# A change to a kernel

A Trainium2 kernel in raw Bass. Each change is traced through the code before it is run; then its result is given, and at the end why.

## The inputs

From the reference program:

~~~python
kernel_name = 'mk_dlrm_tower_d1_rec_r8_c0af91'
~~~

The reference program's inputs, by name, type and shape:

~~~text
dense_ctx: float32 [1024, 16]
ids: int32 [1024, 39]
tbl_0: float32 [1000, 16]
tbl_1: float32 [12500, 16]
tbl_2: float32 [1250, 16]
tbl_3: float32 [12500, 16]
tbl_4: float32 [12500, 16]
tbl_5: float32 [125000, 16]
tbl_6: float32 [1250, 16]
tbl_7: float32 [1000, 16]
tbl_8: float32 [1000, 16]
tbl_9: float32 [1250, 16]
tbl_10: float32 [12500, 16]
tbl_11: float32 [1000, 16]
tbl_12: float32 [125000, 16]
tbl_13: float32 [1000, 16]
tbl_14: float32 [12500, 16]
tbl_15: float32 [1000, 16]
tbl_16: float32 [12500, 16]
tbl_17: float32 [12500, 16]
tbl_18: float32 [12500, 16]
tbl_19: float32 [1000, 16]
tbl_20: float32 [125000, 16]
tbl_21: float32 [1250, 16]
tbl_22: float32 [12500, 16]
tbl_23: float32 [12500, 16]
tbl_24: float32 [125000, 16]
tbl_25: float32 [1250, 16]
tbl_26: float32 [12500, 16]
tbl_27: float32 [12500, 16]
tbl_28: float32 [125000, 16]
tbl_29: float32 [125000, 16]
tbl_30: float32 [12500, 16]
tbl_31: float32 [1000, 16]
tbl_32: float32 [1250, 16]
tbl_33: float32 [1250, 16]
tbl_34: float32 [12500, 16]
tbl_35: float32 [12500, 16]
tbl_36: float32 [12500, 16]
tbl_37: float32 [1250, 16]
tbl_38: float32 [12500, 16]
W_top1: float32 [272, 512]
b_top1: float32 [512]
W_top2: float32 [512, 256]
b_top2: float32 [256]
W_top3: float32 [256, 1]
L0_rec_W1: float32 [128, 39, 39]
L0_rec_b1: float32 [128]
L0_rec_W2: float32 [128, 128, 39]
L0_rec_b2: float32 [128]
~~~

## The kernel

This version passes the check below.

~~~python
from contextlib import ExitStack
import numpy as np
import concourse.bass as bass
from concourse import mybir
F32 = mybir.dt.float32
F32R = mybir.dt.float32r
I32 = mybir.dt.int32
ALU = mybir.AluOpType
ACT = mybir.ActivationFunctionType
AX = mybir.AxisListType
P = 128
B, M, D = 1024, 39, 16
S = 128
NCTX, N1, N2 = 16, 512, 256
DC = 4
CH = DC * P
TILES = B // P
CPT = D // DC
CHUNKS = TILES * CPT
CTS = CHUNKS * DC
KP = 3
EARLY = 32
ROW = D * P
Z_GROUPS = (range(0, 1), range(1, 4), range(4, 7))
NF = 7
NK = M // 2 + 1
F_ROWS = [M * min(KP, NK - KP * t) for t in range(NF)]
MB = 4
NB = -(-M // MB)
BANK_M = [range(MB * k, min(MB * k + MB, M)) for k in range(NB)]
A_BANKS = (0, 2, 4, 6, 8)
V_BANKS = tuple(k for k in range(NB) if k not in A_BANKS)
NA, NV = len(A_BANKS), len(V_BANKS)
V_BEFORE = [sum(len(BANK_M[k]) for k in V_BANKS[:i]) for i in range(NV + 1)]
VM = V_BEFORE[NV]
GB = DC * NB
MAKE_AT = (1, 4, 7, 10, 13, 16, 19)
CONTRACT_AT = (7, 10, 13, 16, 19, 22, 25)
X1_AT = 27
X1L_AT = 31
P1_AT = 34
P1_FOLD_AT = 38
LIFT_AT = (10, 15)
LIFT_COPY_AT = (12, 17)
REP_AT = 26
MERGE_AT = (22, 27, 29)
FOLD_AT = 36
BATCHES = (range(0, 4), range(4, 7))
BATCH_IN = (17, 29)
MLP_AT = (2, 4, 9, 14, 19, 24, 30, 36)
MLP_UNITS = (1, 3, 3, 3, 3, 4, 4, 2)
MLP_STEPS = len(MLP_AT)
RING = 5
P_RING = 3
E_SLOTS = 3
def pair_weights(w1):
    w1 = np.asarray(w1)
    ahead = np.zeros((P, NF, S), w1.dtype)
    back = np.zeros((P, NF, S), w1.dtype)
    for t in range(NF):
        for k in range(KP * t, min(KP * t + KP, NK)):
            for h in range(M):
                p = (k - KP * t) * M + h
                ahead[p, t] = w1[:, h, (h + k) % M]
                if k:
                    back[p, t] = w1[:, (h + k) % M, h]
    return ahead, back
def build(nc, dram, tables, out):
    with ExitStack() as ctx:
        def sb(name, shape, dt=F32):
            return ctx.enter_context(nc.sbuf_tensor(name, shape, dt))
        def ps(name, shape, dt=F32):
            return ctx.enter_context(nc.psum_tensor(name, shape, dt))
        def sem(name):
            return ctx.enter_context(nc.semaphore(name))
        w2h = sb("w2h", [P, M * S], F32R)
        w2l = sb("w2l", [P, M * S], F32R)
        w1 = sb("w1", [P, NF, S])
        wt1 = sb("wt1", [P, 3, N1])
        wt2 = sb("wt2", [P, N1 // P, N2])
        wt3 = sb("wt3", [P, N2 // P])
        bias1 = sb("bias1", [P, 1])
        b2_row = sb("b2_row", [P, S])
        biast1 = sb("biast1", [P, N1 // P])
        biast2 = sb("biast2", [P, N2 // P])
        ident_f = sb("ident_f", [P, P])
        ctx_t = sb("ctx_t", [P, B])
        idx = sb("idx", [P, TILES, M], I32)
        emb = sb("emb", [P, E_SLOTS, M * D])
        e_t = sb("e_t", [P, 5, P])
        z = sb("z", [P, 2, NF + 1, CH])
        x1h = sb("x1h", [P, 2, CH], F32R)
        x1l = sb("x1l", [P, 2, CH], F32R)
        p1acc = sb("p1acc", [P, CH])
        prod = sb("prod", [P, P_RING, NA, CH])
        tree = sb("tree", [P, 2, NA * 2 * S])
        a_sum = sb("a_sum", [P, 2, DC, S])
        acc = sb("acc", [P, 2, 2, DC, S])
        t_sum = sb("t_sum", [P, DC, S])
        p2acc = sb("p2acc", [P, DC, S])
        p1 = sb("p1", [P, B])
        p2 = sb("p2", [P, 4, S])
        p2t = sb("p2t", [P, CH])
        h1 = sb("h1", [P, N1 // P, CH])
        h2 = sb("h2", [P, N2 // P, CH])
        y = sb("y", [1, B])
        w2_f = prod[:, :, :, :].rearrange("p r a n -> p (r a n)")[:, 0:M * S]
        w1_back = tree[:, :, :].rearrange("p r n -> p (r n)")[:, 0:NF * S]
        e_rep = ps("e_rep", [P, CH])
        l1_acc = ps("l1_acc", [P, CH])
        misc = ps("misc", [P, CH])
        bank = ps("bank", [P, RING, CH])
        tail1 = [e_rep[:, 0:P], l1_acc[:, 0:P], misc[:, 0:P], bank[:, 0, 0:P]]
        tail_t, tail3 = bank[:, 1, 0:P], bank[:, 1, 0:P]
        tail2 = [bank[:, 2, 0:P], bank[:, 3, 0:P]]
        back_stage = bank[:, 3:5, :].rearrange("p r n -> p (r n)")[:, 0:NF * S]
        e_rows = [nc.dram_tensor(f"e_rows{r}", ((M + NK - 1) * ROW,), F32) for r in range(2)]
        in_idx0, in_idx, in_ident = sem("in_idx0"), sem("in_idx"), sem("in_ident")
        in_w1, in_w2, in_small = sem("in_w1"), sem("in_w2"), sem("in_small")
        in_emb = [sem(f"in_emb{s}") for s in range(E_SLOTS)]
        out_done = sem("out_done")
        in_late = [sem(f"in_late{s}") for s in range(E_SLOTS)]
        in_rep = [sem(f"in_rep{r}") for r in range(2)]
        et_stored = [sem(f"et_stored{r}") for r in range(2)]
        in_z = [[sem(f"in_z{r}_{k}") for k in range(len(Z_GROUPS))] for r in range(2)]
        back_staged, w1_summed = sem("back_staged"), sem("w1_summed")
        w2h_cast, w2_staged, w2l_made = sem("w2h_cast"), sem("w2_staged"), sem("w2l_made")
        lifted, et_ready, rep_ready = sem("lifted"), sem("et_ready"), sem("rep_ready")
        f_made, f_used = sem("f_made"), sem("f_used")
        x1_relu, x1h_done, x1l_done, l1_free = sem("x1_relu"), sem("x1h_done"), sem("x1l_done"), sem("l1_free")
        p1_done = sem("p1_done")
        bank_ready, a_free, v_step = sem("bank_ready"), sem("a_free"), sem("v_step")
        in_sum = [sem(f"in_sum{r}") for r in range(2)]
        sum3, sum2, sum1, sum0 = sem("sum3"), sem("sum2"), sem("sum1"), sem("sum0")
        sum_first = sem("sum_first")
        merge_step, p2_done = sem("merge_step"), sem("p2_done")
        mlp_mm, mlp_act = sem("mlp_mm"), sem("mlp_act")
        tail_mm, tail_act = sem("tail_mm"), sem("tail_act")
        def wait(eng, s, value):
            if value > 0:
                eng.wait_ge(s, value)
        W2_PIECES = [(CH * k, min(CH * k + CH, M * S)) for k in range(NB)]
        def gathers_before(ct):
            return min((TILES - 1) * M, -(-M * (ct + 9) // 16))
        def wait_early(eng, tile):
            eng.wait_ge(in_emb[tile % E_SLOTS], 16 * EARLY * (tile // E_SLOTS + 1))
        def wait_late(eng, tile):
            eng.wait_ge(in_late[tile % E_SLOTS], 16 * (M - EARLY) * (tile // E_SLOTS + 1))
        def v_steps(ct, i):
            return ct * VM + V_BEFORE[i]
        def wait_bank_free(eng, n):
            ct, k = divmod(n - RING, NB)
            if n < RING:
                return
            if k in A_BANKS:
                eng.wait_ge(a_free, ct * NA + A_BANKS.index(k) + 1)
            else:
                eng.wait_ge(v_step, v_steps(ct, V_BANKS.index(k) + 1))
        block = ctx.enter_context(nc.Block())
        @block.sync
        def _(sp):
            sp.dma_start(idx[:, 0, :], dram["ids"][0:P, :]).then_inc(in_idx0, 16)
            sp.dma_start(ident_f[:, :], dram["ident"]).then_inc(in_ident, 16)
            sp.dma_start(w1_back, dram["w1_back"].rearrange("p t s -> p (t s)")).then_inc(in_w1, 16)
            sp.dma_start(w1[:, :, :], dram["w1_ahead"]).then_inc(in_w1, 16)
            sp.dma_start(idx[:, 1:, :], dram["ids"][P:, :].rearrange("(t p) f -> p t f", p=P)).then_inc(in_idx, 16)
            for g in range(3):
                a, b = 13 * g * S, 13 * (g + 1) * S
                sp.dma_start(w2_f[:, a:b], dram["w2"][:, a:b]).then_inc(in_w2, 16)
            sp.dma_start(bias1[:, :], dram["b1"]).then_inc(in_small, 16)
            sp.dma_start(b2_row[:, :], dram["b2"]).then_inc(in_small, 16)
            sp.dma_start(wt1[:, 0:2, :], dram["W_top1"][0:2 * S, :].rearrange("(k p) n -> p k n", p=P)
                         ).then_inc(in_small, 16)
            sp.dma_start(wt1[0:NCTX, 2, :], dram["W_top1"][2 * S:, :]).then_inc(in_small, 16)
            sp.dma_start(ctx_t[0:NCTX, :], dram["ctx_t"]).then_inc(in_small, 16)
            sp.dma_start(wt2[:, :, :], dram["W_top2"].rearrange("(k p) n -> p k n", p=P)).then_inc(in_small, 16)
            sp.dma_start(wt3[:, :], dram["W_top3"]).then_inc(in_small, 16)
            sp.dma_start(biast1[:, :], dram["b_top1"]).then_inc(in_small, 16)
            sp.dma_start(biast2[:, :], dram["b_top2"]).then_inc(in_small, 16)
            def rows_at(tile, f, ap):
                return bass.AP(tensor=e_rows[tile % 2], offset=f * ROW, ap=ap)
            def store_rows(tile):
                r = tile % 2
                if tile >= 2:
                    for k in range(len(Z_GROUPS)):
                        sp.wait_ge(in_z[1][k], 48 * 2 * (tile - 1))
                    sp.wait_ge(in_rep[1], 48 * 2 * (tile - 1))
                sp.wait_ge(et_ready, 2 * tile + 1)
                sp.dma_start(rows_at(tile, 0, [[P, P], [8 * ROW, 4], [1, P]]), e_t[:, 0:4, :]).then_inc(et_stored[r], 16)
                sp.dma_start(rows_at(tile, M, [[P, P], [8 * ROW, 2], [1, P]]), e_t[:, 0:2, :]).then_inc(et_stored[r], 16)
                sp.dma_start(rows_at(tile, M + 16, [[P, 48], [1, P]]), e_t[0:48, 2, :]).then_inc(et_stored[r], 16)
                sp.wait_ge(et_ready, 2 * tile + 2)
                sp.dma_start(rows_at(tile, 32, [[P, 112], [1, P]]), e_t[0:112, 4, :]).then_inc(et_stored[r], 16)
            def load_shifted(f):
                tile, q = divmod(f, CPT)
                r = f % 2
                sp.wait_ge(et_stored[tile % 2], 64 * (tile // 2 + 1))
                wait(sp, f_used, NF * (f - 1))
                wait(sp, rep_ready, f - 1)
                def piece(h, t, n):
                    return bass.AP(tensor=e_rows[tile % 2], offset=(KP * t + h) * ROW + q * CH,
                                   ap=[[ROW, M], [KP * ROW, n], [1, CH]])
                for h in range(KP):
                    first = bass.AP(tensor=e_rows[tile % 2], offset=q * CH, ap=[[ROW, M], [1, CH]])
                    sp.dma_start(z[h * M:(h + 1) * M, r, NF, :], first).then_inc(in_rep[r], 16)
                for k, ts in enumerate(Z_GROUPS):
                    for h in range(KP):
                        n = sum(KP * t + h < NK for t in ts)
                        sp.dma_start(z[h * M:(h + 1) * M, r, ts[0]:ts[0] + n, :], piece(h, ts[0], n)
                                     ).then_inc(in_z[r][k], 16)
            def store(i):
                a, b = BATCHES[i][0] * P, (BATCHES[i][-1] + 1) * P
                sp.wait_ge(mlp_act, MLP_STEPS * (i + 1))
                sp.dma_start(out[a:b, :].rearrange("n o -> o n"), y[0:1, a:b]).then_inc(out_done, 16)
            for f in range(CHUNKS):
                if f % CPT == 0:
                    store_rows(f // CPT)
                load_shifted(f)
                if f == BATCH_IN[0] + 5:
                    store(0)
            store(1)
            sp.wait_ge(tail_act, 8)
            sp.dma_start(out[B - P:, :].rearrange("n o -> o n"), y[0:1, B - P:]).then_inc(out_done, 16)
            sp.wait_ge(out_done, 16 * 3)
        @block.gpsimd
        def _(pool):
            def gather(n):
                tile, f = divmod(n, M)
                if f == 0 and tile == 0:
                    pool.wait_ge(in_idx0, 16)
                if f == 0 and tile == 1:
                    pool.wait_ge(in_idx, 16)
                if f == 0 and tile >= E_SLOTS:
                    last = (tile - E_SLOTS + 1) * CPT * DC
                    pool.wait_ge(v_step, v_steps(last, 0))
                    pool.wait_ge(a_free, last * NA)
                    pool.wait_ge(lifted, (tile - E_SLOTS + 1) * 2)
                nc.gpsimd.indirect_dma_start(
                    out=emb[:, tile % E_SLOTS, f * D:(f + 1) * D], out_offset=None, in_=tables[f],
                    in_offset=bass.IndirectOffsetOnAxis(ap=idx[:, tile, f:f + 1], axis=0),
                ).then_inc((in_emb if f < EARLY else in_late)[tile % E_SLOTS], 16)
            def products(ct):
                return prod[:, ct % P_RING, :, :].rearrange("p a n -> p (a n)")
            def add_by_transfer(ct):
                pool.wait_ge(a_free, (ct + 1) * NA)
                half = 2 * NA * S
                nc.gpsimd.dma_start(products(ct)[:, 0:half], products(ct)[:, half:2 * half], accum_op=ALU.add
                                    ).then_inc(in_sum[ct % 2], 16)
            def add_first(ct):
                half = 2 * NA * S
                pool.wait_ge(a_free, (ct + 1) * NA)
                nc.gpsimd.tensor_tensor(products(ct)[:, 0:half], products(ct)[:, 0:half], products(ct)[:, half:2 * half],
                                        ALU.add).then_inc(sum_first, 1)
            def add_quarters(ct):
                n = NA * S
                if ct < CTS - 1:
                    pool.wait_ge(in_sum[ct % 2], 16 * (ct // 2 + 1))
                else:
                    pool.wait_ge(sum_first, 1)
                wait(pool, sum0, ct - 1)
                if ct == 0:
                    pool.wait_ge(w1_summed, 1)
                nc.gpsimd.tensor_tensor(tree[:, ct % 2, 0:n], products(ct)[:, 0:n], products(ct)[:, n:2 * n], ALU.add
                                        ).then_inc(sum3, 1)
            def add_inner(ct):
                pool.wait_ge(sum3, ct + 1)
                t = tree[:, ct % 2, :]
                n = NA // 2 * S
                nc.gpsimd.tensor_tensor(t[:, 0:n], t[:, 0:n], t[:, n:2 * n], ALU.add).then_inc(sum2, 1)
            def add_pair(ct):
                pool.wait_ge(sum2, ct + 1)
                t = tree[:, ct % 2, :]
                nc.gpsimd.tensor_tensor(t[:, 0:S], t[:, 0:S], t[:, S:2 * S], ALU.add).then_inc(sum1, 1)
            def add_last(ct):
                pool.wait_ge(sum1, ct + 1)
                c, j = divmod(ct, DC)
                if j == 0:
                    wait(pool, merge_step, 3 * (c - 1))
                t = tree[:, ct % 2, :]
                last = (NA - 1) * S if NA % 2 else 2 * S
                nc.gpsimd.tensor_tensor(a_sum[:, c % 2, j, :], t[:, 0:S], t[:, last:last + S], ALU.add).then_inc(sum0, 1)
            for n in range(M):
                gather(n)
            begun = M
            for ct in range(CTS):
                for n in range(begun, M + gathers_before(ct)):
                    gather(n)
                begun = max(begun, M + gathers_before(ct))
                if ct < CTS - 1:
                    add_by_transfer(ct)
                if ct:
                    add_quarters(ct - 1)
                if ct > 1:
                    add_pair(ct - 2)
                if ct:
                    add_inner(ct - 1)
                if ct > 1:
                    add_last(ct - 2)
            add_pair(CTS - 2)
            add_last(CTS - 2)
            add_first(CTS - 1)
            add_quarters(CTS - 1)
            add_inner(CTS - 1)
            add_pair(CTS - 1)
            add_last(CTS - 1)
        @block.scalar
        def _(act):
            act.wait_ge(in_w1, 32)
            nc.scalar.copy(back_stage, w1_back).then_inc(back_staged, 1)
            for k, (a, b) in enumerate(W2_PIECES):
                act.wait_ge(in_w2, 16 * 3)
                nc.scalar.copy(w2h[:, a:b], w2_f[:, a:b]).then_inc(w2h_cast, 1)
                wait(act, w2l_made, k - 2)
                nc.scalar.copy(bank[:, k % 3, 0:b - a], w2_f[:, a:b]).then_inc(w2_staged, 1)
            act.wait_ge(in_small, 16 * 9)
            def copy_lifted(tile, half):
                act.wait_ge(lifted, 2 * tile + half + 1)
                if tile and not half:
                    act.wait_ge(et_stored[(tile - 1) % 2], 64 * ((tile - 1) // 2 + 1))
                if half:
                    nc.scalar.copy(e_t[0:112, 4, :], misc[0:112, 0:P]).then_inc(et_ready, 1)
                else:
                    nc.scalar.copy(e_t[:, 0:4, :], misc[:, :].rearrange("p (k n) -> p k n", k=4)).then_inc(et_ready, 1)
            def copy_rep(f):
                act.wait_ge(in_rep[f % 2], 48 * (f // 2 + 1))
                wait(act, f_made, NF * f)
                nc.scalar.copy(e_rep[0:KP * M, :], z[0:KP * M, f % 2, NF, :]).then_inc(rep_ready, 1)
            def end_layer1(f):
                act.wait_ge(f_used, NF * (f + 1))
                nc.scalar.activation(l1_acc[:, :], l1_acc[:, :], ACT.Relu, bias=bias1[:, 0:1]).then_inc(x1_relu, 1)
                act.wait_ge(x1_relu, f + 1)
                wait(act, bank_ready, (f - 1) * GB)
                nc.scalar.copy(x1h[:, f % 2, :], l1_acc[:, :]).then_inc(x1h_done, 1)
            def scale_bank(ct, i):
                k, tile, d = A_BANKS[i], ct // (CPT * DC), ct % D
                act.wait_ge(bank_ready, ct * NB + k + 1)
                if i == 0:
                    wait(act, sum3, ct - P_RING + 1)
                    wait_early(act, tile)
                    wait_late(act, tile)
                for n, m in enumerate(BANK_M[k]):
                    last = nc.scalar.activation(prod[:, ct % P_RING, i, n * S:(n + 1) * S],
                                                bank[:, (ct * NB + k) % RING, n * S:(n + 1) * S], ACT.Copy,
                                                scale=emb[:, tile % E_SLOTS, m * D + d:m * D + d + 1])
                last.then_inc(a_free, 1)
            def mlp(i, step):
                tiles = BATCHES[i]
                n = P * len(tiles)
                act.wait_ge(mlp_mm, MLP_STEPS * i + step + 1)
                if step == 0:
                    nc.scalar.copy(p2t[:, 0:n], misc[:, 0:n]).then_inc(mlp_act, 1)
                elif step < 5:
                    nc.scalar.activation(h1[:, step - 1, 0:n], misc[:, 0:n], ACT.Relu, bias=biast1[:, step - 1:step]
                                         ).then_inc(mlp_act, 1)
                elif step < 7:
                    nc.scalar.activation(h2[:, step - 5, 0:n], misc[:, 0:n], ACT.Relu, bias=biast2[:, step - 5:step - 4]
                                         ).then_inc(mlp_act, 1)
                else:
                    a = tiles[0] * P
                    nc.scalar.copy(y[0:1, a:a + n], misc[0:1, 0:n]).then_inc(mlp_act, 1)
            def mlp_tail():
                act.wait_ge(tail_mm, 1)
                nc.scalar.copy(p2t[:, 0:P], tail_t).then_inc(tail_act, 1)
                for o in range(4):
                    act.wait_ge(tail_mm, 2 + o)
                    nc.scalar.activation(h1[:, o, 0:P], tail1[o], ACT.Relu, bias=biast1[:, o:o + 1]
                                         ).then_inc(tail_act, 1)
                for o in range(2):
                    act.wait_ge(tail_mm, 6 + o)
                    nc.scalar.activation(h2[:, o, 0:P], tail2[o], ACT.Relu, bias=biast2[:, o:o + 1]
                                         ).then_inc(tail_act, 1)
                act.wait_ge(tail_mm, 8)
                nc.scalar.copy(y[0:1, B - P:], tail3[0:1, :]).then_inc(tail_act, 1)
            copy_lifted(0, 0)
            copy_lifted(0, 1)
            copy_rep(0)
            for c in range(-1, CHUNKS):
                f = c + 1
                for g in range(GB):
                    if f < CHUNKS and g == X1_AT:
                        end_layer1(f)
                    if c >= 0 and c % CPT == 2 and c // CPT + 1 < TILES and g in LIFT_COPY_AT:
                        copy_lifted(c // CPT + 1, LIFT_COPY_AT.index(g))
                    if f + 1 < CHUNKS and g == REP_AT:
                        copy_rep(f + 1)
                    if c in BATCH_IN:
                        for step in range(MLP_STEPS):
                            if g == MLP_AT[step] + MLP_UNITS[step]:
                                mlp(BATCH_IN.index(c), step)
                    if c >= 0 and g % NB in A_BANKS:
                        scale_bank(c * DC + g // NB, A_BANKS.index(g % NB))
            mlp_tail()
        @block.vector
        def _(dve):
            dve.wait_ge(back_staged, 1)
            nc.vector.tensor_tensor(w1[:, :, :].rearrange("p t s -> p (t s)"),
                                    w1[:, :, :].rearrange("p t s -> p (t s)"), back_stage, ALU.add
                                    ).then_inc(w1_summed, 1)
            for k, (a, b) in enumerate(W2_PIECES):
                dve.wait_ge(w2_staged, k + 1)
                nc.vector.tensor_tensor(w2l[:, a:b], bank[:, k % 3, 0:b - a], w2h[:, a:b].bitcast(F32), ALU.subtract
                                        ).then_inc(w2l_made, 1)
            def make_f(f, t):
                rows = F_ROWS[t]
                dve.wait_ge(rep_ready, f + 1)
                for k, ts in enumerate(Z_GROUPS):
                    if t == ts[0]:
                        dve.wait_ge(in_z[f % 2][k], 48 * (f // 2 + 1))
                nc.vector.tensor_tensor(z[0:rows, f % 2, t, :], e_rep[0:rows, :], z[0:rows, f % 2, t, :], ALU.mult
                                        ).then_inc(f_made, 1)
            def make_x1l(f):
                dve.wait_ge(x1h_done, f + 1)
                nc.vector.tensor_tensor(x1l[:, f % 2, :], l1_acc[:, :], x1h[:, f % 2, :].bitcast(F32), ALU.subtract
                                        ).then_inc(x1l_done, 1)
            def sum_p1(f):
                tile, q = divmod(f, CPT)
                if q == 0:
                    wait(dve, p1_done, tile)
                    nc.vector.tensor_copy(p1acc[:, :], l1_acc[:, :]).then_inc(l1_free, 1)
                    return
                dve.wait_ge(l1_free, f)
                nc.vector.tensor_tensor(p1acc[:, :], p1acc[:, :], l1_acc[:, :], ALU.add).then_inc(l1_free, 1)
            def fold_p1(tile):
                dve.wait_ge(l1_free, CPT * (tile + 1))
                nc.vector.tensor_reduce(p1[:, tile * P:(tile + 1) * P], p1acc[:, :].rearrange("p (d b) -> p b d", d=DC),
                                        AX.X, ALU.add).then_inc(p1_done, 1)
            def scale_add_bank(ct, i):
                k, tile, d = V_BANKS[i], ct // (CPT * DC), ct % D
                c, j = divmod(ct, DC)
                dve.wait_ge(bank_ready, ct * NB + k + 1)
                if i == 0:
                    wait(dve, merge_step, 3 * (c - 1))
                    wait_early(dve, tile)
                    wait_late(dve, tile)
                for n, m in enumerate(BANK_M[k]):
                    step = V_BEFORE[i] + n
                    src = bank[:, (ct * NB + k) % RING, n * S:(n + 1) * S]
                    scale = emb[:, tile % E_SLOTS, m * D + d:m * D + d + 1]
                    dst = acc[:, c % 2, step % 2, j, :]
                    if step >= 2:
                        dve.wait_ge(v_step, ct * VM + step - 1)
                    if step == 1:
                        nc.vector.tensor_scalar(dst, src, scale, None, ALU.mult).then_inc(v_step, 1)
                    else:
                        nc.vector.scalar_tensor_tensor(dst, src, scale, dst if step else b2_row[:, :],
                                                       ALU.mult, ALU.add).then_inc(v_step, 1)
            def merge(c, n, a=0, b=DC, first=0):
                tile, q = divmod(c, CPT)
                step = 3 * c + first
                wait(dve, merge_step, step + n)
                if n == 0:
                    dve.wait_ge(v_step, v_steps(4 * c + b, 0))
                    nc.vector.tensor_tensor(t_sum[:, a:b, :], acc[:, c % 2, 0, a:b, :], acc[:, c % 2, 1, a:b, :], ALU.add
                                            ).then_inc(merge_step, 1)
                if n == 1:
                    dve.wait_ge(sum0, 4 * c + b)
                    nc.vector.tensor_tensor(t_sum[:, a:b, :], t_sum[:, a:b, :], a_sum[:, c % 2, a:b, :], ALU.add
                                            ).then_inc(merge_step, 1)
                if n == 2 and q == 0:
                    wait(dve, p2_done, tile)
                    nc.vector.tensor_scalar(p2acc[:, a:b, :], t_sum[:, a:b, :], 0.0, None, ALU.max
                                            ).then_inc(merge_step, 1)
                if n == 2 and q > 0:
                    nc.vector.scalar_tensor_tensor(p2acc[:, a:b, :], t_sum[:, a:b, :], 0.0, p2acc[:, a:b, :],
                                                   ALU.max, ALU.add).then_inc(merge_step, 1)
            def fold_p2(tile):
                dve.wait_ge(merge_step, 3 * CPT * (tile + 1) + (3 if tile == TILES - 1 else 0))
                if tile == BATCHES[1][0]:
                    dve.wait_ge(mlp_mm, 1)
                if tile == TILES - 1:
                    dve.wait_ge(mlp_mm, MLP_STEPS + 1)
                nc.vector.tensor_reduce(p2[:, tile % 4, :], p2acc[:, :, :].rearrange("p c s -> p s c"), AX.X, ALU.add
                                        ).then_inc(p2_done, 1)
            dve.wait_ge(in_small, 16 * 9)
            for c in range(-1, CHUNKS):
                f = c + 1
                for g in range(GB):
                    if c >= 0 and g % NB in V_BANKS:
                        scale_add_bank(c * DC + g // NB, V_BANKS.index(g % NB))
                    if f < CHUNKS and g in MAKE_AT:
                        make_f(f, MAKE_AT.index(g))
                    if f < CHUNKS and g == X1L_AT:
                        make_x1l(f)
                    if f < CHUNKS and g == P1_AT:
                        sum_p1(f)
                    if f < CHUNKS and f % CPT == CPT - 1 and g == P1_FOLD_AT:
                        fold_p1(f // CPT)
                    if c >= 1 and g in MERGE_AT:
                        merge(c - 1, MERGE_AT.index(g))
                    if c >= CPT and c % CPT == 0 and g == FOLD_AT:
                        fold_p2(c // CPT - 1)
            for n in range(3):
                merge(CHUNKS - 1, n, 0, DC - 1)
            for n in range(3):
                merge(CHUNKS - 1, n, DC - 1, DC, 3)
            fold_p2(TILES - 1)
        @block.tensor
        def _(pe):
            pe.wait_ge(in_ident, 16)
            def lift(tile, half):
                slot = tile % E_SLOTS
                if half:
                    wait_late(pe, tile)
                    pe.wait_ge(et_ready, 2 * tile + 1)
                    nc.tensor.transpose(misc[0:112, 0:P], emb[:, slot, 4 * P:], ident_f[:, :]).then_inc(lifted, 1)
                    return
                wait_early(pe, tile)
                wait(pe, et_ready, 2 * tile)
                wait(pe, mlp_act, MLP_STEPS * sum(c < CPT * tile - 2 for c in BATCH_IN))
                for k in range(4):
                    last = nc.tensor.transpose(misc[:, k * P:(k + 1) * P], emb[:, slot, k * P:(k + 1) * P],
                                               ident_f[:, :])
                last.then_inc(lifted, 1)
            def contract(f, t):
                rows = F_ROWS[t]
                pe.wait_ge(f_made, NF * f + t + 1)
                if t == 0:
                    pe.wait_ge(w1_summed, 1)
                    wait(pe, l1_free, f)
                    wait(pe, x1l_done, f)
                nc.tensor.matmul(l1_acc[:, :], w1[0:rows, t, :], z[0:rows, f % 2, t, :],
                                 start=(t == 0), stop=(t == NF - 1)).then_inc(f_used, 1)
            def layer2_bank(c, j, k):
                ct = c * DC + j
                if j == 0 and k == 0:
                    if c == 0:
                        pe.wait_ge(w2l_made, NB)
                    pe.wait_ge(x1l_done, c + 1)
                n = ct * NB + k
                wait_bank_free(pe, n)
                out_bank = bank[:, n % RING, :]
                a, b = W2_PIECES[k]
                xh, xl = x1h[:, c % 2, j * P:(j + 1) * P], x1l[:, c % 2, j * P:(j + 1) * P]
                ops = [(xh, w2h), (xh, w2l), (xl, w2h)] if k % 2 == 0 else [(xl, w2h), (xh, w2h), (xh, w2l)]
                for n, (x, w) in enumerate(ops):
                    last = nc.tensor.matmul(out_bank[:, 0:b - a], x, w[:, a:b], start=(n == 0), stop=(n == 2))
                last.then_inc(bank_ready, 1)
            def mlp_unit(i, step, unit):
                tiles = BATCHES[i]
                a, n = tiles[0] * P, P * len(tiles)
                if unit == 0:
                    wait(pe, mlp_act, MLP_STEPS * i + step)
                if step == 0:
                    pe.wait_ge(et_ready, 2 * (BATCH_IN[i] // CPT + 1))
                    pe.wait_ge(p2_done, tiles[-1] + 1)
                    pe.wait_ge(in_small, 16 * 9)
                    for k in range(len(tiles)):
                        last = nc.tensor.transpose(misc[:, k * P:(k + 1) * P], p2[:, k, :], ident_f[:, :])
                elif step < 5:
                    o = step - 1
                    w, x = [(wt1[:, 0, :], p1[:, a:a + n]), (wt1[:, 1, :], p2t[:, 0:n]),
                            (wt1[0:NCTX, 2, :], ctx_t[0:NCTX, a:a + n])][unit]
                    if unit == 0:
                        pe.wait_ge(p1_done, tiles[-1] + 1)
                    last = nc.tensor.matmul(misc[:, 0:n], w[:, o * P:(o + 1) * P], x, start=(unit == 0), stop=(unit == 2))
                elif step < 7:
                    o = step - 5
                    last = nc.tensor.matmul(misc[:, 0:n], wt2[:, unit, o * P:(o + 1) * P], h1[:, unit, 0:n],
                                            start=(unit == 0), stop=(unit == 3))
                else:
                    last = nc.tensor.matmul(misc[0:1, 0:n], wt3[:, unit:unit + 1], h2[:, unit, 0:n],
                                            start=(unit == 0), stop=(unit == 1))
                if unit == MLP_UNITS[step] - 1:
                    last.then_inc(mlp_mm, 1)
            def mlp_tail():
                a = B - P
                pe.wait_ge(p1_done, TILES)
                pe.wait_ge(mlp_act, 2 * MLP_STEPS)
                pe.wait_ge(l1_free, CHUNKS)
                pe.wait_ge(f_made, NF * CHUNKS)
                for n in range(CTS * NB, CTS * NB + RING):
                    wait_bank_free(pe, n)
                for o in range(4):
                    nc.tensor.matmul(tail1[o], wt1[0:NCTX, 2, o * P:(o + 1) * P], ctx_t[0:NCTX, a:], start=True, stop=False)
                    nc.tensor.matmul(tail1[o], wt1[:, 0, o * P:(o + 1) * P], p1[:, a:], start=False, stop=False)
                pe.wait_ge(p2_done, TILES)
                nc.tensor.transpose(tail_t, p2[:, 3, :], ident_f[:, :]).then_inc(tail_mm, 1)
                pe.wait_ge(tail_act, 1)
                for o in range(4):
                    nc.tensor.matmul(tail1[o], wt1[:, 1, o * P:(o + 1) * P], p2t[:, 0:P], start=False, stop=True
                                     ).then_inc(tail_mm, 1)
                for k in range(N1 // P):
                    pe.wait_ge(tail_act, 2 + k)
                    for o in range(N2 // P):
                        last = nc.tensor.matmul(tail2[o], wt2[:, k, o * P:(o + 1) * P], h1[:, k, 0:P],
                                                start=(k == 0), stop=(k == 3))
                        if k == 3:
                            last.then_inc(tail_mm, 1)
                for k in range(N2 // P):
                    pe.wait_ge(tail_act, 6 + k)
                    last = nc.tensor.matmul(tail3[0:1, :], wt3[:, k:k + 1], h2[:, k, 0:P], start=(k == 0), stop=(k == 1))
                last.then_inc(tail_mm, 1)
            lift(0, 0)
            lift(0, 1)
            for c in range(-1, CHUNKS):
                f = c + 1
                for g in range(GB):
                    if c >= 0 and c % CPT == 2 and c // CPT + 1 < TILES and g in LIFT_AT:
                        lift(c // CPT + 1, LIFT_AT.index(g))
                    if f < CHUNKS and g in CONTRACT_AT:
                        contract(f, CONTRACT_AT.index(g))
                    if c in BATCH_IN:
                        for step in range(MLP_STEPS):
                            if MLP_AT[step] <= g < MLP_AT[step] + MLP_UNITS[step]:
                                mlp_unit(BATCH_IN.index(c), step, g - MLP_AT[step])
                    if c >= 0:
                        layer2_bank(c, g // NB, g % NB)
            mlp_tail()
def kernel(**inputs):
    from concourse import bacc
    from concourse.bass_utils import run_bass_kernel_spmd
    nc = bacc.Bacc("TRN2", target_bir_lowering=False, num_devices=1)
    arrays = {}
    def load(name, a):
        a = np.ascontiguousarray(a)
        arrays[name] = a
        return nc.dram_tensor(name, a.shape, mybir.dt.from_np(a.dtype), kind="ExternalInput").ap()
    def columns(a):
        return np.asarray(a).reshape(-1, P).T
    ahead, back = pair_weights(inputs["L0_rec_W1"])
    dram = {
        "ids": load("ids", inputs["ids"]),
        "ident": load("ident_const", np.eye(P, dtype=np.float32)),
        "w1_ahead": load("w1_ahead", ahead),
        "w1_back": load("w1_back", back),
        "w2": load("w2_by_h", np.asarray(inputs["L0_rec_W2"]).transpose(1, 2, 0).reshape(S, M * S)),
        "ctx_t": load("ctx_transposed", np.asarray(inputs["dense_ctx"]).T),
        "W_top1": load("w_top1", inputs["W_top1"]),
        "W_top2": load("w_top2", inputs["W_top2"]),
        "W_top3": load("w_top3", columns(inputs["W_top3"])),
        "b1": load("cin_b1", columns(inputs["L0_rec_b1"])),
        "b2": load("cin_b2", np.broadcast_to(np.asarray(inputs["L0_rec_b2"]), (P, S))),
        "b_top1": load("mlp_b1", columns(inputs["b_top1"])),
        "b_top2": load("mlp_b2", columns(inputs["b_top2"])),
    }
    tables = [load(f"tbl_{f}", inputs[f"tbl_{f}"]) for f in range(M)]
    out = nc.dram_tensor("y_out", (B, 1), F32, kind="ExternalOutput").ap()
    build(nc, dram, tables, out)
    result = run_bass_kernel_spmd(nc, [arrays], core_ids=[0])
    return result.results[0]["y_out"]
~~~

## The check

Each version is built for the chip and then run in the instruction-level simulator with its race detector on. The run must end, and the outputs must be finite and agree with the reference within bounds. A version can fail by a data race, a semaphore race, a deadlock, NaN or inf, wrong values, a read of memory that it has not written, or a refusal by the build. The simulator fills memory that was never written with NaN and refuses most reads of bytes that still belong to an earlier tile.

## Change 1, to the kernel above

~~~diff
--- before.py
+++ after.py
@@ -53,6 +53,10 @@
 RING = 5
 P_RING = 3
 E_SLOTS = 3
+SPREAD = 3
+WARM_FROM = 26
+WARM_EACH = 3
+WARM_X1 = 8
 def pair_weights(w1):
     w1 = np.asarray(w1)
     ahead = np.zeros((P, NF, S), w1.dtype)
@@ -65,6 +69,14 @@
                 if k:
                     back[p, t] = w1[:, (h + k) % M, h]
     return ahead, back
+def spread_rows():
+    sel = np.zeros((M, SPREAD + 1, KP * M), np.float32)
+    for s in range(SPREAD + 1):
+        for k in range(KP):
+            for h in range(M):
+                f = h if s == 0 else (h + KP * (s - 1) + k) % M
+                sel[f, s, k * M + h] = 1.0
+    return sel
 def build(nc, dram, tables, out):
     with ExitStack() as ctx:
         def sb(name, shape, dt=F32):
@@ -84,6 +96,7 @@
         biast1 = sb("biast1", [P, N1 // P])
         biast2 = sb("biast2", [P, N2 // P])
         ident_f = sb("ident_f", [P, P])
+        sel = sb("sel", [M, SPREAD + 1, KP * M])
         ctx_t = sb("ctx_t", [P, B])
         idx = sb("idx", [P, TILES, M], I32)
         emb = sb("emb", [P, E_SLOTS, M * D])
@@ -105,6 +118,7 @@
         h2 = sb("h2", [P, N2 // P, CH])
         y = sb("y", [1, B])
         w2_f = prod[:, :, :, :].rearrange("p r a n -> p (r a n)")[:, 0:M * S]
+        rep_copy = prod[0:KP * M, 0, 0, :]
         w1_back = tree[:, :, :].rearrange("p r n -> p (r n)")[:, 0:NF * S]
         e_rep = ps("e_rep", [P, CH])
         l1_acc = ps("l1_acc", [P, CH])
@@ -125,6 +139,8 @@
         in_z = [[sem(f"in_z{r}_{k}") for k in range(len(Z_GROUPS))] for r in range(2)]
         back_staged, w1_summed = sem("back_staged"), sem("w1_summed")
         w2h_cast, w2_staged, w2l_made = sem("w2h_cast"), sem("w2_staged"), sem("w2l_made")
+        in_sel, d0_turned, d0_ready, spread = sem("in_sel"), sem("d0_turned"), sem("d0_ready"), sem("spread")
+        rep_copied = sem("rep_copied")
         lifted, et_ready, rep_ready = sem("lifted"), sem("et_ready"), sem("rep_ready")
         f_made, f_used = sem("f_made"), sem("f_used")
         x1_relu, x1h_done, x1l_done, l1_free = sem("x1_relu"), sem("x1h_done"), sem("x1l_done"), sem("l1_free")
@@ -167,6 +183,7 @@
             for g in range(3):
                 a, b = 13 * g * S, 13 * (g + 1) * S
                 sp.dma_start(w2_f[:, a:b], dram["w2"][:, a:b]).then_inc(in_w2, 16)
+            sp.dma_start(sel[:, :, :], dram["sel"]).then_inc(in_sel, 16)
             sp.dma_start(bias1[:, :], dram["b1"]).then_inc(in_small, 16)
             sp.dma_start(b2_row[:, :], dram["b2"]).then_inc(in_small, 16)
             sp.dma_start(wt1[:, 0:2, :], dram["W_top1"][0:2 * S, :].rearrange("(k p) n -> p k n", p=P)
@@ -200,11 +217,12 @@
                 def piece(h, t, n):
                     return bass.AP(tensor=e_rows[tile % 2], offset=(KP * t + h) * ROW + q * CH,
                                    ap=[[ROW, M], [KP * ROW, n], [1, CH]])
-                for h in range(KP):
+                for h in range(KP if f else 0):
                     first = bass.AP(tensor=e_rows[tile % 2], offset=q * CH, ap=[[ROW, M], [1, CH]])
                     sp.dma_start(z[h * M:(h + 1) * M, r, NF, :], first).then_inc(in_rep[r], 16)
                 for k, ts in enumerate(Z_GROUPS):
-                    for h in range(KP):
+                    ts = [t for t in ts if f or t >= SPREAD]
+                    for h in range(KP if ts else 0):
                         n = sum(KP * t + h < NK for t in ts)
                         sp.dma_start(z[h * M:(h + 1) * M, r, ts[0]:ts[0] + n, :], piece(h, ts[0], n)
                                      ).then_inc(in_z[r][k], 16)
@@ -322,7 +340,7 @@
                 else:
                     nc.scalar.copy(e_t[:, 0:4, :], misc[:, :].rearrange("p (k n) -> p k n", k=4)).then_inc(et_ready, 1)
             def copy_rep(f):
-                act.wait_ge(in_rep[f % 2], 48 * (f // 2 + 1))
+                act.wait_ge(in_rep[f % 2], 48 * (f // 2 + f % 2))
                 wait(act, f_made, NF * f)
                 nc.scalar.copy(e_rep[0:KP * M, :], z[0:KP * M, f % 2, NF, :]).then_inc(rep_ready, 1)
             def end_layer1(f):
@@ -373,7 +391,11 @@
                 nc.scalar.copy(y[0:1, B - P:], tail3[0:1, :]).then_inc(tail_act, 1)
             copy_lifted(0, 0)
             copy_lifted(0, 1)
-            copy_rep(0)
+            act.wait_ge(d0_turned, 1)
+            nc.scalar.copy(z[0:M, 0, NF, :], bank[0:M, SPREAD, :]).then_inc(d0_ready, 1)
+            act.wait_ge(rep_ready, 1)
+            act.wait_ge(w2l_made, NB)
+            nc.scalar.copy(rep_copy, e_rep[0:KP * M, :]).then_inc(rep_copied, 1)
             for c in range(-1, CHUNKS):
                 f = c + 1
                 for g in range(GB):
@@ -403,9 +425,16 @@
             def make_f(f, t):
                 rows = F_ROWS[t]
                 dve.wait_ge(rep_ready, f + 1)
+                if f == 0 and t < SPREAD:
+                    dve.wait_ge(rep_copied, 1)
+                    dve.wait_ge(spread, t + 1)
+                    nc.vector.tensor_tensor(z[0:rows, 0, t, :], rep_copy[0:rows, :], bank[0:rows, t, :], ALU.mult
+                                            ).then_inc(f_made, 1)
+                    return
                 for k, ts in enumerate(Z_GROUPS):
-                    if t == ts[0]:
-                        dve.wait_ge(in_z[f % 2][k], 48 * (f // 2 + 1))
+                    if t == ts[0] or (f == 0 and t == SPREAD and t in ts):
+                        loads = f // 2 + (0 if f % 2 == 0 and k == 0 else 1)
+                        dve.wait_ge(in_z[f % 2][k], 48 * loads)
                 nc.vector.tensor_tensor(z[0:rows, f % 2, t, :], e_rep[0:rows, :], z[0:rows, f % 2, t, :], ALU.mult
                                         ).then_inc(f_made, 1)
             def make_x1l(f):
@@ -590,8 +619,32 @@
                     pe.wait_ge(tail_act, 6 + k)
                     last = nc.tensor.matmul(tail3[0:1, :], wt3[:, k:k + 1], h2[:, k, 0:P], start=(k == 0), stop=(k == 1))
                 last.then_inc(tail_mm, 1)
+            def warm(n):
+                for _ in range(n):
+                    nc.tensor.matmul(bank[:, 4, :], w2h[:, 0:P], w2h[:, 0:CH], start=True, stop=True)
+            def spread_first():
+                for d in range(DC):
+                    turned = emb[:, 0, :].rearrange("p (f d) -> p d f", d=D)[:, d, :]
+                    last = nc.tensor.transpose(bank[0:M, SPREAD, d * P:(d + 1) * P], turned, ident_f[:, :])
+                last.then_inc(d0_turned, 1)
+                pe.wait_ge(in_sel, 16)
+                pe.wait_ge(d0_ready, 1)
+                nc.tensor.matmul(e_rep[0:KP * M, :], sel[:, 0, :], z[0:M, 0, NF, :], start=True, stop=True
+                                 ).then_inc(rep_ready, 1)
+                for t in range(SPREAD):
+                    nc.tensor.matmul(bank[0:KP * M, t, :], sel[:, t + 1, :], z[0:M, 0, NF, :], start=True, stop=True
+                                     ).then_inc(spread, 1)
+            pe.wait_ge(w2l_made, NB)
+            pe.wait_ge(w1_summed, 1)
+            for n in range(WARM_FROM, EARLY):
+                pe.wait_ge(in_emb[0], 16 * n)
+                warm(WARM_EACH)
             lift(0, 0)
+            for n in range(M - EARLY):
+                wait(pe, in_late[0], 16 * n)
+                warm(WARM_EACH)
             lift(0, 1)
+            spread_first()
             for c in range(-1, CHUNKS):
                 f = c + 1
                 for g in range(GB):
@@ -599,6 +652,8 @@
                         lift(c // CPT + 1, LIFT_AT.index(g))
                     if f < CHUNKS and g in CONTRACT_AT:
                         contract(f, CONTRACT_AT.index(g))
+                        if f == 0 and g == CONTRACT_AT[-1]:
+                            warm(WARM_X1)
                     if c in BATCH_IN:
                         for step in range(MLP_STEPS):
                             if MLP_AT[step] <= g < MLP_AT[step] + MLP_UNITS[step]:
@@ -621,6 +676,7 @@
     dram = {
         "ids": load("ids", inputs["ids"]),
         "ident": load("ident_const", np.eye(P, dtype=np.float32)),
+        "sel": load("spread_const", spread_rows()),
         "w1_ahead": load("w1_ahead", ahead),
         "w1_back": load("w1_back", back),
         "w2": load("w2_by_h", np.asarray(inputs["L0_rec_W2"]).transpose(1, 2, 0).reshape(S, M * S)),
~~~

### Trace

1. The diff in order.
- Constants `SPREAD = 3`, `WARM_FROM = 26`, `WARM_EACH = 3`, `WARM_X1 = 8`; host function `spread_rows` makes a [39, 4, 117] one-hot array.
- New SBUF `sel` (1872 bytes per partition); `rep_copy` is a view of `prod` slot 0, bank index 0.
- New semaphores `in_sel`, `d0_turned`, `d0_ready`, `spread`, `rep_copied`.
- SP loads `sel`. For f = 0 it skips the three `in_rep[0]` loads and z columns t < 3.
- `copy_rep` changes its `in_rep` count.
- ACT replaces `copy_rep(0)` by a copy of PSUM bank 3 to `z[0:M, 0, NF]` and a copy of `e_rep` to `rep_copy`.
- DVE `make_f` takes a separate path for f = 0, t < 3, and changes its `in_z` counts.
- PE gains `warm`, `spread_first`, waits on `w2l_made`, `w1_summed`, `in_emb[0]`, `in_late[0]`, and warm matmuls in the loop.
- The host loads `spread_const`.

2. Space. The listed SBUF tensors sum to about 195140 bytes; with `sel` about 197012, against about 212992 usable. There is room. PSUM is unchanged at eight banks.

3. DMA counts at f = 0. Group 0 becomes `[]`, so `range(KP if ts else 0)` issues nothing. Group 1 becomes `[3]`, n = 1 for each h, three DMAs, 48. Group 2 is whole, 48. `make_f(0, 3)`: k = 1 gives loads = 1, wait 48. `make_f(0, 4)`: k = 2, 48. At f = 2, k = 0: loads = 1, wait 48, the first loads of that semaphore. At f = 1: 0 + 1 = 1. At f = 30, k = 0: 15, and even chunks 2..30 are 15 loads. `in_rep`: f = 1 gives 1, f = 2 gives 1, f = 31 gives 16. `store_rows` reads only index 1 semaphores, untouched. The counts agree.

4. Values. `piece(h, t, n)` reads row `KP*t + h` plus the row index; `sel` for s = t + 1 picks `(h + 3t + k) % 39` at partition `k*39 + h`. These match, and the wrap matches the repeated rows. `turned` for d is `emb[:, 0, f*16 + d]`; its transpose lands at column d*128 + b, which is the layout of q = 0. s = 0 picks f = h, the replica that the skipped DMA made. `F_ROWS[0..2]` is 117, the rows written by the matmuls.

5. Operand legality. The transposes take a [128, 39] stationary with step 16 and write [39, 128] of fp32, four into the 2 KiB of bank 3. The spread matmuls have K = 39, M = 117, N = 512, one bank each, fp32 on both sides. DVE's new `tensor_tensor` has one SBUF input and one PSUM input; the Trainium skill permits one PSUM tensor input on VectorE, and the copy to `rep_copy` is what keeps it to one. `warm` uses F32R on both operands.

6. Do the PE writes to `bank` race with the setup? Banks 0..2 were staged by ACT and read by DVE; `pe.wait_ge(w2l_made, NB)` covers all ten reads and the `w2h` casts before them. Banks 3 and 4 held `back_stage`; `pe.wait_ge(w1_summed, 1)` covers the DVE read. Both waits precede the first `warm`.

7. Later users of banks 0..4. `layer2_bank` for n < 5 does not wait for a free bank. ACT's read of bank 3 precedes `d0_ready`, awaited by PE. DVE's reads of banks 0..2 raise `f_made`, awaited by `contract(0, t)` ahead of layer 2. Warm matmuls in bank 4 are PE's own and nothing reads them. Ordered.

8. `e_rep` and `rep_copy`. ACT reads `e_rep` after `rep_ready` ≥ 1; DVE first reads `e_rep` at t = 3, after t = 0 awaited `rep_copied`, so ACT and DVE never read that bank together. `copy_rep(1)` waits `f_made` ≥ 7. `rep_copy` overlays `w2_f[:, 0:512]`, whose ACT readers are earlier and whose chain ends in `w2l_made` = 10. `scale_bank(0, 0)` overwrites it after `bank_ready`, behind `x1l_done` and so behind all of `make_f(0, *)`.

9. `z[0:M, 0, NF]`: ACT writes, PE reads after `d0_ready`; the f = 2 DMA waits `f_used` ≥ 7, which PE raises after `spread_first`. `rep_ready` gains a PE increment, but ACT adds its own only after waiting for it. Closed by `act.wait_ge(rep_ready, 1)`.

10. Deadlock? PE waits for ACT and DVE setup, which need only SP loads and each other. `lift(0, 0)`, `copy_lifted`, `lift(0, 1)`, `spread_first`, `d0_ready`, `rep_ready`, `rep_copied` run in one direction. The warm loop's largest waits are 16*31 of 512 and 16*6 of 112, which are reached. No cycle.

11. Can different increments meet the warm waits? The lines are `pe.wait_ge(in_emb[0], 16 * n)` for n = 26..31 and `wait(pe, in_late[0], 16 * n)` for n = 1..6. The gathers are issued by `for n in range(M): gather(n)` with no wait between them, so all 32 increments of `in_emb[0]` can be in flight. At n = 26 the wait is for 416 of 512. The Trainium skill states that a DMA's 16 engines finish independently, that DMAs in flight on one semaphore can fill each other's count, and that nothing orders DMAs across engines. So 416 can be reached with parts of gathers 26..31 while an earlier one is unfinished, and the remaining increments are unordered with the wait. The same holds for `in_late[0]` ≥ 16..96 with seven gathers in flight.

12. Does this harm data? `warm` reads only `w2h`, and the lifts afterwards wait the full 512 and 112, so no stale byte is used. The fault is only in the semaphore: a wait that different sets of increments can satisfy. Every DMA wait in the earlier code asks for the whole of what is outstanding: `in_w2` 48, `in_small` 144, `in_emb` 16*32, with `in_sum` split by parity. The new waits are the first at partial counts.

13. Weighing. Counts, values, banks and operand rules close. What remains is step 11, which arises on every build since the gathers are always in flight together. A detector that checks semaphores should report the partial wait on `in_emb[0]` first. The doubt is whether gathers on one issuing queue are treated as ordered there, or whether a wait guarding no data is let through. The forecast is a semaphore race.

Verdict before the run: it fails with a semaphore race (chance of passing: 36 in 100).

### Result

The version failed with a semaphore race.

~~~text
SemaphoreRace: PE (I-13612) waits for semaphore $106 in_emb0 >= 416, which can be met by Pool (I-624) (incremented it to 16), Pool (I-627) (incremented it to 32), Pool (I-630) (incremented it to 48), Pool (I-633) (incremented it to 64), Pool (I-636) (incremented it to 80), Pool (I-639) (incremented it to 96), Pool (I-642) (incremented it to 112), Pool (I-645) (incremented it to 128), Pool (I-648) (incremented it to 144), Pool (I-651) (incremented it to 160), Pool (I-654) (incremented it to 176), Pool (I-657) (incremented it to 192), Pool (I-660) (incremented it to 208), Pool (I-663) (incremented it to 224), Pool (I-666) (incremented it to 240), Pool (I-669) (incremented it to 256), Pool (I-672) (incremented it to 272), Pool (I-675) (incremented it to 288), Pool (I-678) (incremented it to 304), Pool (I-681) (incremented it to 320), Pool (I-684) (incremented it to 336), Pool (I-687) (incre
~~~

## Trying a fix

Step 11 found it: PE's 416 on `in_emb0` is `16 * n` at n = 26, against Pool's 32 gathers in flight; the printed list is cut. `in_late[0]` has the same slip. Each gather that paces a `warm` needs its own semaphore, awaited in full, with the shared counts reduced.

~~~diff
--- before.py
+++ after.py
@@ -135,4 +135,7 @@
         out_done = sem("out_done")
         in_late = [sem(f"in_late{s}") for s in range(E_SLOTS)]
+        pace = {f: sem(f"in_pace{f}") for f in (*range(WARM_FROM - 1, EARLY - 1), *range(EARLY, M - 1))}
+        paced_early = sum(f < EARLY for f in pace)
+        paced_late = len(pace) - paced_early
         in_rep = [sem(f"in_rep{r}") for r in range(2)]
         et_stored = [sem(f"et_stored{r}") for r in range(2)]
@@ -160,7 +163,9 @@
             return min((TILES - 1) * M, -(-M * (ct + 9) // 16))
         def wait_early(eng, tile):
-            eng.wait_ge(in_emb[tile % E_SLOTS], 16 * EARLY * (tile // E_SLOTS + 1))
+            paced = 0 if tile % E_SLOTS else paced_early
+            eng.wait_ge(in_emb[tile % E_SLOTS], 16 * (EARLY * (tile // E_SLOTS + 1) - paced))
         def wait_late(eng, tile):
-            eng.wait_ge(in_late[tile % E_SLOTS], 16 * (M - EARLY) * (tile // E_SLOTS + 1))
+            paced = 0 if tile % E_SLOTS else paced_late
+            eng.wait_ge(in_late[tile % E_SLOTS], 16 * ((M - EARLY) * (tile // E_SLOTS + 1) - paced))
         def v_steps(ct, i):
             return ct * VM + V_BEFORE[i]
@@ -254,8 +259,11 @@
                     pool.wait_ge(a_free, last * NA)
                     pool.wait_ge(lifted, (tile - E_SLOTS + 1) * 2)
+                landed = (in_emb if f < EARLY else in_late)[tile % E_SLOTS]
+                if tile == 0 and f in pace:
+                    landed = pace[f]
                 nc.gpsimd.indirect_dma_start(
                     out=emb[:, tile % E_SLOTS, f * D:(f + 1) * D], out_offset=None, in_=tables[f],
                     in_offset=bass.IndirectOffsetOnAxis(ap=idx[:, tile, f:f + 1], axis=0),
-                ).then_inc((in_emb if f < EARLY else in_late)[tile % E_SLOTS], 16)
+                ).then_inc(landed, 16)
             def products(ct):
                 return prod[:, ct % P_RING, :, :].rearrange("p a n -> p (a n)")
@@ -638,9 +646,10 @@
             pe.wait_ge(w1_summed, 1)
             for n in range(WARM_FROM, EARLY):
-                pe.wait_ge(in_emb[0], 16 * n)
+                pe.wait_ge(pace[n - 1], 16)
                 warm(WARM_EACH)
             lift(0, 0)
             for n in range(M - EARLY):
-                wait(pe, in_late[0], 16 * n)
+                if n:
+                    pe.wait_ge(pace[EARLY + n - 1], 16)
                 warm(WARM_EACH)
             lift(0, 1)
~~~

Each pacing wait now asks for the full 16 of a single gather. Tile 0 leaves 26 gathers on `in_emb[0]` and one on `in_late[0]`, and the slot 0 waits subtract six each. PE collects all twelve new semaphores before the matching lifts; ACT and DVE inherit that order through `bank_ready`. The risks are the count of 69 semaphores and a hidden fault in the `spread_first` path, which the recount found ordered. Chance of passing: 84 in 100.

The patched version passed the check.

The pass confirms that full waits on separate semaphores cure the fault with pacing kept; it was not run on a chip. The forecast's "69 semaphores" is wrong: 54, five of the change and twelve new make 71. Each early `warm` now follows one named gather instead of a count. ACT and DVE no longer await the twelve gathers themselves and rely on `bank_ready`. The `in_late[0]` hunk had no run of its own.

## Why change 1 failed

The rule, drawn from the message and in line with the Trainium skill on DMAs that share a semaphore: a wait on DMA increments that may all be in flight together must ask for all of them. Before the change, PE's tile 0 waits asked for the full 512 and 112.

On a chip the code settles that no data is harmed: `warm` reads `w2h` and writes `bank[:, 4, :]`, unread before layer 2 overwrites it. An early pass would only shift warm matmuls.

The trace in hindsight. The forecast was right, and step 11 decided it. Recounted: 195140 bytes plus 1872 is 197012; the largest partial waits are 496 and 96; the chunk counts of 15 and 16 loads hold.

Step 12 overstates: the new waits are not the first below what has been issued. In `store_rows`, `sp.wait_ge(in_z[1][k], 48 * 2 * (tile - 1))` asks for 96 at tile 2 with 192 issued, and `in_rep[1]` likewise. Those waits pass the check. Before the loads of chunk 5 are issued, `load_shifted(5)` waits on `f_used` and `rep_ready`, which imply that the loads of chunks 1 and 3 have landed. The later increments are thus ordered after the 96 that are counted, and cannot stand in for them.

The result settles the doubt of step 13: at this wait the increments of gathers on one Pool queue are not taken as ordered, and a wait that guards no data is still refused. The patched version keeps the `spread_first` path, `rep_copy` and the changed counts of `in_rep` and `in_z`, so steps 3 to 9 stand in the simulator. The waits on `in_late[0]` at 16 to 96 would likely be refused too; no run tested them alone. No step rested on left-out lines.

To carry over. When a change adds waits that pace work against several DMAs in flight on one semaphore, check that each wait asks for the whole count of the DMAs that may be in flight together; a partial count of those is refused by this checker even where the work it paces touches none of the DMAs' data. An increment that is ordered after the wait, or after the increments that the wait counts, may be left out of the count. To pace on a single DMA, give it its own semaphore and lower the shared counts to match.
